# A change to a kernel

A Trainium2 kernel in raw Bass. Each change is traced through the code before it is run; then its result is given, and at the end why.

## The inputs

From the reference program:

~~~python
kernel_name = 'mk_prb_d1_jaxref_r4_b26716'
_drawn_inputs = setup_inputs
def setup_inputs(seed: int=0):
    np.random.seed(seed)
    _w = jnp.asarray
    def _L0_attn_setup():
        import jax, jax.numpy as jnp
        import numpy as np
        import math
        D_MODEL = 512
        NUM_HEADS = 16
        HEAD_DIM = D_MODEL // NUM_HEADS
        key = jax.random.key(seed)
        k_x, k_wqkv, k_bqkv, k_wo, k_bo = jax.random.split(key, 5)
        B, S = (2, 512)
        scale = 1.0 / math.sqrt(D_MODEL)
        return {'x': jax.random.normal(k_x, (B, S, D_MODEL), dtype=jnp.float32), 'w_qkv': jax.random.normal(k_wqkv, (3 * D_MODEL, D_MODEL), dtype=jnp.float32) * scale, 'b_qkv': jax.random.normal(k_bqkv, (3 * D_MODEL,), dtype=jnp.float32) * 0.01, 'w_out': jax.random.normal(k_wo, (D_MODEL, D_MODEL), dtype=jnp.float32) * scale, 'b_out': jax.random.normal(k_bo, (D_MODEL,), dtype=jnp.float32) * 0.01}
    _L0_attn_in = _L0_attn_setup()
    def _L0_ffn_setup():
        import jax, jax.numpy as jnp
        import numpy as np
        HIDDEN = 512
        INTER = 1408
        B, S = (2, 512)
        def _ternary(key, shape):
            return jax.random.randint(key, shape, -1, 2).astype(jnp.float32)
        key = jax.random.key(seed)
        ks = jax.random.split(key, 7)
        x = jax.random.normal(ks[0], (B, S, HIDDEN), dtype=jnp.float32)
        gate_w = _ternary(ks[1], (INTER, HIDDEN))
        up_w = _ternary(ks[2], (INTER, HIDDEN))
        down_w = _ternary(ks[3], (HIDDEN, INTER))
        gate_s = jax.random.uniform(ks[4], (INTER,), minval=0.01, maxval=0.1, dtype=jnp.float32)
        up_s = jax.random.uniform(ks[5], (INTER,), minval=0.01, maxval=0.1, dtype=jnp.float32)
        down_s = jax.random.uniform(ks[6], (HIDDEN,), minval=0.01, maxval=0.1, dtype=jnp.float32)
        return {'x': x, 'gate_w': gate_w, 'up_w': up_w, 'down_w': down_w, 'gate_s': gate_s, 'up_s': up_s, 'down_s': down_s}
    _L0_ffn_in = _L0_ffn_setup()
    _d = {'L0_attn_x': _L0_attn_in['x'], 'L0_attn_w_qkv': _L0_attn_in['w_qkv'], 'L0_attn_b_qkv': _L0_attn_in['b_qkv'], 'L0_attn_w_out': _L0_attn_in['w_out'], 'L0_attn_b_out': _L0_attn_in['b_out'], 'L0_ffn_gate_w': _L0_ffn_in['gate_w'], 'L0_ffn_up_w': _L0_ffn_in['up_w'], 'L0_ffn_down_w': _L0_ffn_in['down_w'], 'L0_ffn_gate_s': _L0_ffn_in['gate_s'], 'L0_ffn_up_s': _L0_ffn_in['up_s'], 'L0_ffn_down_s': _L0_ffn_in['down_s']}
    _x0 = _d['L0_attn_x']
    _d['L0_attn_x'] = jax.random.normal(jax.random.fold_in(jax.random.key(seed), 1), (16, 512, 512), dtype=_x0.dtype)
    del _x0
    return _d
def setup_inputs(seed=0):
    import zlib
    import numpy as np
    out = dict(_drawn_inputs(seed))
    spreads = {}
    factors = {'L0_attn_b_qkv': 8.0, 'L0_attn_b_out': 8.0}
    for name, (base, spread) in spreads.items():
        noise = np.random.default_rng([zlib.crc32(name.encode()), seed]).standard_normal(out[name].shape)
        drawn = base * np.exp(spread * noise) if base else spread * noise
        out[name] = jnp.asarray(drawn.astype(out[name].dtype))
    for name, factor in factors.items():
        out[name] = (out[name] * factor).astype(out[name].dtype)
    return out
~~~

## The kernel

This version passes the check below. Parts that the changes do not touch are left out, as marked.

~~~python
from contextlib import ExitStack
import math
import concourse.bass as bass
from concourse import mybir
F32 = mybir.dt.float32
F16 = mybir.dt.float16
I32 = mybir.dt.int32
ALU = mybir.AluOpType
ACT = mybir.ActivationFunctionType
AX = mybir.AxisListType.X
ABSMAX = bass.bass_isa.ReduceOp.absmax
P = 128
B, S, D = 16, 512, 512
H, HD = 16, 32
FF = 1408
EPS = 1e-5
DC = D // P
TT = S // P
# ... lines 19 to 21 left out
HG = P // HD
KQ = 3 * HD
MROWS = 2
KS_ROWS = KQ + MROWS
MSCALE = 1024.0
BIGHALF = 32768.0
OW = 66
HSHIFT = 2.0 ** -7
PW = 1280
POFF = [0, 512, 1024, 896]
# ... lines 32 to 34 left out
ITEMS = [("v", 2), ("v", 3)]
for f in range(NT):
    if f in QK_BEFORE:
        ITEMS += [(kind, t) for t in QK_BEFORE[f] for kind in "qk"]
    ITEMS += [("g", f), ("u", f)]
STEPS = range(-1, H + 1)
PLACES = {-1: (4, 2, 2)} | {s: (2, 1, 1) for s in range(H - 1)}
def lay_out():
    parts = [(n, k) for n, (kind, _) in enumerate(ITEMS) for k in range(PARTS[kind])]
    placed, ends = {}, {}
    for step, counts in PLACES.items():
        for place, count in enumerate(counts):
            placed[step, place], parts = parts[:count], parts[count:]
            for n, k in placed[step, place]:
                if k == PARTS[ITEMS[n][0]] - 1:
                    ends.setdefault((step, place), []).append(n)
    assert not parts
    return placed, ends
PLACED, ENDS = lay_out()
def qk_count(kind, t):
    return 2 * t + (kind == "k") + 1
STACK_DMAS = 6
PER = dict(
    qk_ready=QK, v_ready=TT, max_scores_ready=3 * H, max_rows_ready=H, scores_ready=H, pv_ready=H,
    gate_ready=NT, up_ready=NT, down_ready=TT, proj_ready=TT, attn_turned=DC, x_turned=DC,
    qk_hi=QK, v_hi=TT, max_stored=H, exp_done=H, p_hi=H, o_lo_part=H, tanh_done=NT, h_hi=NT,
# ... lines 61 to 67 stand in the diff
    stacked3=16 * STACK_DMAS * DC, x_loaded=16, res_loaded=16 * TT,
    out_stored=16 * TT,
)
LN_SEMS = {"ln_stats", "ln_moments", "ln_vareps", "ln_norm", "ln_hi", "ln_lo", "ln_rstd", "x_loaded",
           "x_turned", "x_t_done"}
QKV, GATE, UP, OUT, DOWN = range(5)
WIDTHS = [E3, FF, FF, D, D]
CHUNKS = [DC, DC, DC, DC, NT]
WB = 512
BLOCKS = [c * w // WB for c, w in zip(CHUNKS, WIDTHS)]
FIRST_BLOCK = [sum(BLOCKS[:i]) for i in range(5)]
GROUP, LAG = 2, 4
GROUPS = [[(FIRST_BLOCK[i] + j, min(GROUP, BLOCKS[i] - j)) for j in range(0, BLOCKS[i], GROUP)]
          for i in range(5)]
MAX_COL = {QKV: 0, "hidden": 1, GATE: 2, UP: 3, OUT: 4, DOWN: 5, "bias": 6}
def groups_until(i):
    return sum(len(g) for g in GROUPS[:i + 1])
def at(b, name, n):
    return b * PER[name] + n
def block_program(nc, x, w_qkv_t, b_qkv, w_out_t, b_out, gate_t, up_t, down_t, gate_s, up_s, down_s, out):
    with ExitStack() as ctx:
        def sb(name, shape, dt=F32):
            return ctx.enter_context(nc.sbuf_tensor(name, shape, dt))
        x_t = sb("x_t", [P, DC, 2, S], F16)
        n_stack, n_v, n_p, n_h, n_o = H * S, TT * H * OW, 8 * PW, 2 * NT * S, 2 * TT * D
        n_weights = 2 * WB * sum(BLOCKS)
        memory = sb("memory", [P, n_weights + 2 * n_stack + n_v + n_p + n_h + n_o], F16)
        stage = sb("stage", [P, 2, 2, 2, S], F16)
        hidden_tmp = sb("hidden_tmp", [P, 2, S])
        bout_bc = sb("bout_bc", [P, D])
        downs_bc = sb("downs_bc", [P, D])
        bv_bc = sb("bv_bc", [P, D])
        ident = sb("ident", [P, P], F16)
        big_ident = sb("big_ident", [P, P], F16)
        future = sb("future", [P, P], F16)
        bqk = sb("bqk", [P, QK])
        gs = sb("gs", [P, NT])
        us = sb("us", [P, NT])
        tanh_scale = sb("tanh_scale", [P, NT])
        h_scale = sb("h_scale", [P, NT])
        amax = sb("amax", [P, 8])
        part_max = sb("part_max", [P, 4])
        amax_all = sb("amax_all", [P, 8])
        two = sb("two", [P, 8])
        inv = sb("inv", [P, 8])
        cst = sb("cst", [P, 8])
        lo_block = sb("lo_block", [P, BLOCKS[GATE] + BLOCKS[UP]])
        lo_max = sb("lo_max", [P, 2])
        lo_flag = sb("lo_flag", [P, 2])
        stats = sb("stats", [P, TT, 6])
        moments = sb("moments", [P, TT, 2])
# ... lines 119 to 131 stand in the diff
        o_vv = o_qs + n_stack
        o_p = o_vv + n_v
        o_oh = o_p + n_p
        def area(offset, n):
            return memory[:, offset:offset + n]
        ks = area(o_ks, n_stack).rearrange("p (s n) -> p s n", s=H)
        qs = area(o_qs, n_stack).rearrange("p (s n) -> p s n", s=H)
        vv = area(o_vv, n_v).rearrange("p (k h w) -> p k h w", k=TT, h=H)
        p32 = [area(o_p + 2 * PW * i, 2 * PW).bitcast(F32) for i in range(2)]
        p32_blocks = [area(o_p + 2 * PW * i, 2 * 3 * 512).bitcast(F32)
                      .rearrange("p (a n) -> p a n", a=3)[:, :, 0:P] for i in range(2)]
        ph = [area(o_p + 4 * PW + PW * i, PW) for i in range(2)]
        pl = [area(o_p + 6 * PW + PW * i, PW) for i in range(2)]
        h_all = area(o_ht, n_h).rearrange("p (i w n) -> p i w n", i=NT, w=2)
        o_hl = area(o_oh, n_o).rearrange("p (w t n) -> p w t n", w=2, t=TT)
        o_t = area(o_qs, 2 * DC * S).rearrange("p (c w n) -> p c w n", c=DC, w=2)
        ffn_out = area(o_qs + 2 * DC * S, 2 * TT * D).bitcast(F32).rearrange("p (t n) -> p t n", t=TT)
        res = area(o_vv, 2 * TT * D).bitcast(F32).rearrange("p (t n) -> p t n", t=TT)
        x_in = area(o_p, 2 * TT * D).bitcast(F32).rearrange("p (t n) -> p t n", t=TT)
        x_hl = area(o_p + 2 * TT * D, 2 * TT * D).rearrange("p (w t n) -> p w t n", w=2, t=TT)
        def h_t(w, f, toks=slice(0, S)):
            return h_all[:, NT - 1 - f, w, toks]
# ... lines 154 to 157 left out
        def weight(i, w, chunk, cols):
            at_col = chunk * WIDTHS[i] + cols.start
            block, col = FIRST_BLOCK[i] + at_col // WB, at_col % WB
            n = cols.stop - cols.start
# ... lines 162 to 164 left out
        sem = {n: ctx.enter_context(nc.semaphore(n)) for n in PER}
# ... lines 166 to 193 left out
        def _(sp):
# ... lines 195 to 209 left out
            def row(b, last):
                for t in range(DC):
                    for j in range(HG):
# ... lines 213 to 215 left out
                        for side, dst in enumerate([qs, ks]):
# ... lines 217 to 219 left out
                            for g in range(3):
                                part = [(0, 0, 1), (0, 1, 0)][side][g]
                                sp.dma_start(dst[g * HD:(g + 1) * HD, t * HG + j, :],
                                             stage[j * HD:(j + 1) * HD, t % 2, side, part, :])\
                                  .then_inc(sem[name], 16)
                sp.wait_ge(sem["pv_ready"], at(b, "pv_ready", H))
                if not last:
                    sp.dma_start(x_in, x[b + 1].rearrange("(t p) n -> p t n", p=P)).then_inc(sem["x_loaded"], 16)
                for t in range(TT):
                    sp.dma_start(res[:, t, :], x[b].rearrange("(t p) n -> p t n", p=P)[:, t, :])\
                      .then_inc(sem["res_loaded"], 16)
                for t in range(TT):
                    sp.wait_ge(sem["out_added"], at(b, "out_added", t + 1))
                    sp.dma_start(out[b].rearrange("(t p) n -> p t n", p=P)[:, t, :], res[:, t, :])\
# ... lines 234 to 240 left out
        def _(pe):
            def mm(o, l, r, start, stop):
                return nc.tensor.matmul(o, lhsT=l, rhs=r, start=start, stop=stop, skip_group_check=True)
            def turn_x(b):
# ... lines 245 to 247 left out
                for c in range(DC):
                    for w in range(2):
                        for t in range(TT):
                            last = nc.tensor.transpose(
                                ps[:, 4 + c, :].bitcast(F16)[:, w * S + t * P:w * S + (t + 1) * P],
# ... lines 253 to 266 left out
            def row(b, first, last_row):
                def qk_part(bank, kind, t, k):
                    a, v = [(0, 0), (1, 0), (0, 1)][k]
                    col = (t + (DC if kind == "k" else 0)) * P
                    for c in range(DC):
                        last = mm(ps[:, bank, :], weight(QKV, a, c, slice(col, col + P)), x_t[:, c, v, :],
# ... lines 273 to 275 left out
                def v_part(bank, t, k):
                    a, v = [(0, 0), (1, 0), (0, 1)][k]
                    for c in range(DC):
                        last = mm(ps[:, bank, :], x_t[:, c, v, t * P:(t + 1) * P], weight(QKV, a, c, slice(2 * D, E3)),
# ... lines 280 to 282 left out
                def ffn_part(bank, i, f, k, name):
                    cols = slice(f * P, (f + 1) * P)
                    for c in range(DC):
                        last = mm(ps[:, bank, :], weight(i, 0, c, cols), x_t[:, c, k, :], k == 0 and c == 0,
# ... lines 287 to 289 left out
                    else:
                        with pe.If(has_lo["gate, up"] != 0):
                            for c in range(DC):
                                mm(ps[:, bank, :], weight(i, 1, c, cols), x_t[:, c, 0, :], False, False)
                def bank_read(n):
                    if n < 2:
                        return
                    kind, i = ITEMS[n - 2]
                    if kind == "v":
                        pe.wait_ge(sem["v_biased"], at(b, "v_biased", i + 1))
                    elif kind == "g":
                        pe.wait_ge(sem["gated"], at(b, "gated", i + 1))
                    elif kind == "u":
# ... lines 303 to 305 left out
                def fill(step, place):
                    for n, k in PLACED.get((step, place), []):
                        kind, i = ITEMS[n]
                        bank = 6 + n % 2
                        if first and k == 0 and (kind, i) == ("g", 0):
                            ffn_weights_ready()
                        if k == 0:
                            bank_read(n)
                        if kind == "v":
                            v_part(bank, i, k)
                        elif kind in "qk":
                            qk_part(bank, kind, i, k)
                        elif kind == "g":
                            ffn_part(bank, GATE, i, k, "gate_ready")
                        else:
                            ffn_part(bank, UP, i, k, "up_ready")
                pe.wait_ge(sem["x_t_done"], at(b, "x_t_done", DC))
                if first:
# ... lines 324 to 330 stand in the diff
                    for k in range(3):
                        v_part(4 + t, t, k)
                def scores_for_max(s, val):
                    name = f"stacked{s % HG}"
# ... lines 335 to 341 stand in the diff
                    for n, (qts) in enumerate([(3,), (0, 2), (1,)]):
                        if n == 2 and val >= 0:
                            values(val)
                        if n == 2 and s > 0:
                            pe.wait_ge(sem["exp_done"], at(b, "exp_done", s))
                        for qt in qts:
                            bank, col = AOFF[qt]
                            w = (qt + 1) * P
                            mm(ps[:, bank, col:col + w], qs[0:KQ, s, qt * P:(qt + 1) * P],
                               ks[0:KQ, s, 0:w], True, False)
                            last = mm(ps[:, bank, col + w - P:col + w], big_ident[:, :], future[:, :], False, True)
                        last.then_inc(sem["max_scores_ready"], 1)
                def max_rows(s):
                    pe.wait_ge(sem["max_lo"], at(b, "max_lo", s + 1))
                    for qt in range(TT):
                        last = mm(ps[0:MROWS, 3, qt * P:(qt + 1) * P], max_hl[:, qt, :], ident[:, :], True, True)
                    last.then_inc(sem["max_rows_ready"], 1)
                def scores(s):
                    pe.wait_ge(sem["max_stored"], at(b, "max_stored", s + 1))
                    for kt in (0, 1, 3, 2):
                        w = S - kt * P
                        last = mm(ps_flat[:, POFF[kt]:POFF[kt] + w], ks[0:KS_ROWS, s, kt * P:(kt + 1) * P],
                                  qs[0:KS_ROWS, s, kt * P:S], True, True)
                    last.then_inc(sem["scores_ready"], 1)
                def values(s):
                    if s == 0:
# ... lines 368 to 374 stand in the diff
                            cols = slice(POFF[kt] + (qt - kt) * P, POFF[kt] + (qt - kt + 1) * P)
                            mm(ps[:, 5, qt * OW:(qt + 1) * OW], ph[s % 2][:, cols], vv[:, kt, s, :], kt == 0, False)
                            last = mm(ps[:, 5, qt * OW:qt * OW + HD + 2], pl[s % 2][:, cols],
                                      vv[:, kt, s, 0:HD + 2], False, kt == qt)
                    last.then_inc(sem["pv_ready"], 1)
                for step in STEPS[:-2]:
                    nxt, val = step + 1, step - 1
                    scores_for_max(nxt, val)
                    fill(step, 0)
                    max_rows(nxt)
                    fill(step, 1)
                    scores(nxt)
                    fill(step, 2)
                def down(t):
                    if t == 0:
                        pe.wait_ge(sem["h_lo"], at(b, "h_lo", NT - 1))
                        pe.wait_ge(sem["exp_done"], at(b, "exp_done", H))
                        pe.wait_ge(sem["max_stored"], at(b, "max_stored", H))
                    toks = slice(t * P, (t + 1) * P)
                    groups = [range(NT - 1), range(NT - 1, NT)] if t == 0 else [range(NT)]
                    for tiles in groups:
                        if NT - 1 in tiles:
                            pe.wait_ge(sem["h_lo"], at(b, "h_lo", NT))
                        for i in tiles:
                            mm(ps[:, t, :], h_t(0, i, toks), weight(DOWN, 0, i, slice(0, D)), i == 0, False)
                        with pe.If(has_lo["down"] != 0):
                            for i in tiles:
                                mm(ps[:, t, :], h_t(0, i, toks), weight(DOWN, 1, i, slice(0, D)), False, False)
                        for i in tiles:
                            last = mm(ps[:, t, :], h_t(1, i, toks), weight(DOWN, 0, i, slice(0, D)), False, i == NT - 1)
                    last.then_inc(sem["down_ready"], 1)
                def turn_attention():
                    pe.wait_ge(sem["o_lo"], at(b, "o_lo", H))
                    pe.wait_ge(sem["hidden"], at(b, "hidden", NT))
                    for c in range(DC):
                        for w in range(2):
                            for t in range(TT):
                                last = nc.tensor.transpose(
                                    ps[:, 4 + c, :].bitcast(F16)[:, w * S + t * P:w * S + (t + 1) * P],
                                    o_hl[:, w, t, c * P:(c + 1) * P], ident[:, :])
                        last.then_inc(sem["attn_turned"], 1)
                def project(t):
                    pe.wait_ge(sem["ffn_scaled"], at(b, "ffn_scaled", t + 1))
                    if t == 0:
                        pe.wait_ge(sem["attn_t_done"], at(b, "attn_t_done", DC))
                    toks = slice(t * P, (t + 1) * P)
                    for k, (a, v) in enumerate([(0, 0), (1, 0), (0, 1)]):
                        for c in range(DC):
                            last = mm(ps[:, t, :], o_t[:, c, v, toks], weight(OUT, a, c, slice(0, D)),
                                      k == 0 and c == 0, k == 2 and c == DC - 1)
                    last.then_inc(sem["proj_ready"], 1)
                values(H - 2)
# ... lines 427 to 429 left out
                values(H - 1)
# ... lines 431 to 445 left out
        def _(act):
            def ln_hi(b):
                for t in range(TT):
                    act.wait_ge(sem["ln_norm"], at(b, "ln_norm", t + 1))
                    nc.scalar.copy(x_hl[:, 0, t, :], x_in[:, t, :]).then_inc(sem["ln_hi"], 1)
# ... lines 451 to 462 left out
            def keep_x(b, first):
                if not first:
                    act.wait_ge(sem["up_ready"], at(b - 1, "up_ready", NT))
                for c in range(DC):
                    act.wait_ge(sem["x_turned"], at(b, "x_turned", c + 1))
                    nc.scalar.copy(x_t[:, c, :, :].rearrange("p w n -> p (w n)"),
                                   ps[:, 4 + c, :].bitcast(F16)).then_inc(sem["x_t_done"], 1)
            keep_x(0, True)
            act.wait_ge(qkv_scaled, N_QKV_SCALED)
            def row(b, first, last_row):
                def qk_hi(bank, kind, t):
# ... lines 474 to 478 left out
                    nc.scalar.activation(stage[:, t % 2, int(kind == "k"), 0, :], ps[:, bank, :], ACT.Identity,
                                         bias=bqk[:, tile:tile + 1]).then_inc(sem["qk_hi"], 1)
                def v_hi(t):
# ... lines 482 to 484 left out
                    nc.scalar.copy(vv[:, t, :, 0:HD], hidden_tmp[:, t % 2, :].rearrange("p (h d) -> p h d", h=H))\
                        .then_inc(sem["v_hi"], 1)
                def tanh(bank, f):
# ... lines 488 to 490 left out
                    else:
                        act.wait_ge(sem["h_lo"], at(b, "h_lo", f - 1))
                    nc.scalar.activation(hidden_tmp[:, f % 2, :], ps[:, bank, :], ACT.Tanh,
                                         scale=tanh_scale[:, f:f + 1]).then_inc(sem["tanh_done"], 1)
                def h_hi(f):
                    act.wait_ge(sem["hidden"], at(b, "hidden", f + 1))
                    nc.scalar.copy(h_t(0, f), hidden_tmp[:, f % 2, :]).then_inc(sem["h_hi"], 1)
                def first_read(step, place):
                    for n in ENDS.get((step, place), []):
                        kind, i = ITEMS[n]
                        if kind in "qk":
                            qk_hi(6 + n % 2, kind, i)
                        elif kind == "g":
                            tanh(6 + n % 2, i)
                def second_read(step, place):
                    for n in ENDS.get((step, place), []):
                        kind, i = ITEMS[n]
                        if kind == "v":
# ... lines 509 to 514 stand in the diff
                v_hi(1)
                for step in STEPS:
                    nxt, val = step + 1, step - 1
                    first_read(step - 1, 2)
                    if 0 <= step < H:
                        act.wait_ge(sem["masked"], at(b, "masked", step + 1))
                        if step >= 2:
                            act.wait_ge(sem["pv_ready"], at(b, "pv_ready", step - 1))
                        nc.scalar.copy(ph[step % 2], p32[step % 2]).then_inc(sem["p_hi"], 1)
                    if 0 <= val:
                        act.wait_ge(sem["pv_ready"], at(b, "pv_ready", val + 1))
                        if val:
                            act.wait_ge(sem["o_sum"], at(b, "o_sum", val))
                        nc.scalar.copy(o_lo_sb[:, :, :], ps[:, 5, 0:TT * OW].rearrange(
                            "p (t w) -> p t w", t=TT)[:, :, HD + 2:OW]).then_inc(sem["o_lo_part"], 1)
                    if first and step in SPLIT_AT_START:
                        act.wait_ge(ffn_in_scaled, N_FFN_IN_SCALED)
                        split_hi(*SPLIT_AT_START[step])
                    if nxt < H:
                        act.wait_ge(sem["max_rows_ready"], at(b, "max_rows_ready", nxt + 1))
# ... lines 535 to 540 stand in the diff
                        if nxt >= 2:
                            act.wait_ge(sem["p_lo"], at(b, "p_lo", nxt - 1))
                        nc.scalar.activation(p32[nxt % 2], ps_flat[:, 0:PW], ACT.Exp,
                                             scale=cst[:, 0:1]).then_inc(sem["exp_done"], 1)
                    second_read(step, 0)
                    second_read(step, 1)
                    if first and step in SPLIT_AT_END:
                        split_hi(*SPLIT_AT_END[step])
                    if first and step + 1 in OUTS_SPLIT:
                        act.wait_ge(outs_scaled, 3)
                        split_hi(*OUTS_SPLIT[step + 1])
                for c in range(DC):
                    act.wait_ge(sem["attn_turned"], at(b, "attn_turned", c + 1))
                    if c == 0:
                        act.wait_ge(sem["scores_ready"], at(b, "scores_ready", H))
                    nc.scalar.copy(o_t[:, c, :, :].rearrange("p w n -> p (w n)"),
                                   ps[:, 4 + c, :].bitcast(F16)).then_inc(sem["attn_t_done"], 1)
# ... lines 558 to 565 left out
        def _(dve):
# ... lines 567 to 578 left out
            def power_of_two(cols, count, done):
                v.tensor_scalar(amax_all[:, cols], amax_all[:, cols], 2.0 ** -60, None, ALU.max).then_inc(scaling, 1)
                dve.wait_ge(scaling, count + 1)
                v.tensor_scalar(two[:, cols].bitcast(I32), amax_all[:, cols].bitcast(I32), 0x7F800000, None,
                                ALU.bitwise_and).then_inc(scaling, 1)
                dve.wait_ge(scaling, count + 2)
                v.reciprocal(inv[:, cols], two[:, cols]).then_inc(done, 3)
                dve.wait_ge(done, 3)
            def split_lo(i, groups):
                for n in groups:
                    dve.wait_ge(w_hi_done, groups_until(i - 1) + n + 1)
                    block, count = GROUPS[i][n]
                    v.scalar_tensor_tensor(out=part_of(1, block, count),
                                           in0=float32_of(block, count).rearrange("p (j n) -> p j n", n=WB),
                                           scalar=inv[:, MAX_COL[i]:MAX_COL[i] + 1], in1=part_of(0, block, count),
                                           op0=ALU.mult, op1=ALU.subtract).then_inc(w_lo_done, 1)
# ... lines 595 to 600 left out
            def prepare_qkv():
                dve.wait_ge(smalls_loaded, 16 * 6)
                hid, bias = MAX_COL["hidden"], MAX_COL["bias"]
                v.tensor_tensor(h_scale[:, :], gs[:, :], us[:, :], ALU.mult).then_inc(max_found, 1)
# ... lines 605 to 617 left out
                power_of_two(slice(0, 2), 0, qkv_scaled)
                split_lo(QKV, range(len(GROUPS[QKV])))
                v.tensor_scalar(bqk[:, :], bqk[:, :], inv[:, 0:1], None, ALU.mult).then_inc(qkv_scaled, 1)
                v.tensor_scalar(bv_bc[:, :], bv_bc[:, :], inv[:, 0:1], None, ALU.mult).then_inc(qkv_scaled, 1)
                v.tensor_scalar(h_scale[:, :], h_scale[:, :], inv[:, hid:hid + 1], HSHIFT, ALU.mult, ALU.mult)\
                    .then_inc(qkv_scaled, 1)
                v.tensor_scalar(cst[:, 0:1], two[:, 0:1], two[:, 0:1], 1.0 / math.sqrt(HD), ALU.mult, ALU.mult)\
# ... lines 625 to 627 left out
            def scale_ffn_in():
                dve.wait_ge(max_reduced, 2)
                power_of_two(slice(2, 4), 2, ffn_in_scaled)
                v.tensor_scalar(tanh_scale[:, :], gs[:, :], two[:, 2:3], 0.5, ALU.mult, ALU.mult)\
                    .then_inc(ffn_in_scaled, 1)
            def scale_outs():
                dve.wait_ge(max_reduced, 3)
                power_of_two(slice(4, 6), 4, outs_scaled)
                v.tensor_tensor(cst[:, 1:2], two[:, 0:1], two[:, 4:5], ALU.mult).then_inc(outs_scaled, 1)
                v.tensor_scalar(cst[:, 2:3], two[:, 1:2], two[:, 2:3], 0.5 / HSHIFT, ALU.mult, ALU.mult)\
                    .then_inc(outs_scaled, 1)
                dve.wait_ge(outs_scaled, 5)
                v.tensor_scalar(cst[:, 2:3], cst[:, 2:3], two[:, 3:4], two[:, 5:6], ALU.mult, ALU.mult)\
                    .then_inc(outs_scaled, 1)
                dve.wait_ge(outs_scaled, 6)
            def layernorm(b):
# ... lines 644 to 650 left out
                v.tensor_scalar(vareps[:, :], moments[:, :, 1], EPS, None, ALU.add).then_inc(sem["ln_vareps"], 1)
            def normalise(b):
                dve.wait_ge(sem["ln_rstd"], at(b, "ln_rstd", 1))
                for t in range(TT):
                    v.tensor_scalar(x_in[:, t, :], x_in[:, t, :], moments[:, t, 0:1], rstd[:, t:t + 1],
                                    ALU.subtract, ALU.mult).then_inc(sem["ln_norm"], 1)
                for t in range(TT):
                    dve.wait_ge(sem["ln_norm"], at(b, "ln_norm", t + 1))
                    dve.wait_ge(sem["ln_hi"], at(b, "ln_hi", t + 1))
                    v.tensor_tensor(x_hl[:, 1, t, :], x_in[:, t, :], x_hl[:, 0, t, :], ALU.subtract)\
# ... lines 661 to 664 left out
            def row(b, first, last_row):
                def qk_lo(bank, kind, t):
# ... lines 667 to 669 left out
                    v.scalar_tensor_tensor(out=stage[:, t % 2, int(kind == "k"), 1, :], in0=ps[:, bank, :],
                                           scalar=bqk[:, tile:tile + 1],
                                           in1=stage[:, t % 2, int(kind == "k"), 0, :],
                                           op0=ALU.add, op1=ALU.subtract).then_inc(sem["qk_lo"], 1)
                def v_bias(bank, t):
                    dve.wait_ge(sem["v_ready"], at(b, "v_ready", t + 1))
                    if t >= 2:
                        dve.wait_ge(sem["v_lo"], at(b, "v_lo", t - 1))
                    v.tensor_tensor(hidden_tmp[:, t % 2, :], ps[:, bank, :], bv_bc[:, :], ALU.add)\
                        .then_inc(sem["v_biased"], 1)
                def v_lo(t):
                    dve.wait_ge(sem["v_hi"], at(b, "v_hi", t + 1))
                    v.tensor_tensor(vv[:, t, :, HD + 2:OW],
                                    hidden_tmp[:, t % 2, :].rearrange("p (h d) -> p h d", h=H),
                                    vv[:, t, :, 0:HD], ALU.subtract).then_inc(sem["v_lo"], 1)
                def gated(bank, f):
                    dve.wait_ge(sem["tanh_done"], at(b, "tanh_done", f + 1))
                    v.scalar_tensor_tensor(out=hidden_tmp[:, f % 2, :], in0=hidden_tmp[:, f % 2, :], scalar=1.0,
                                           in1=ps[:, bank, :], op0=ALU.add, op1=ALU.mult).then_inc(sem["gated"], 1)
                def hidden(bank, f):
                    dve.wait_ge(sem["gated"], at(b, "gated", f + 1))
                    dve.wait_ge(sem["up_ready"], at(b, "up_ready", f + 1))
# ... lines 692 to 701 stand in the diff
                        bank = 6 + n % 2
                        if kind == "v":
                            v_bias(bank, i)
                        elif kind in "qk":
                            qk_lo(bank, kind, i)
                        elif kind == "g":
                            gated(bank, i)
                        else:
                            hidden(bank, i)
                def second_read(step, place):
                    for n in ENDS.get((step, place), []):
# ... lines 713 to 751 stand in the diff
                qk_lo(1, "k", 0)
                if first:
                    reduce_max(UP, 1, 3)
                for t in range(2):
                    v_bias(4 + t, t)
                for t in range(2):
                    v_lo(t)
                if first:
                    reduce_max(UP, 2, 3)
                for step in STEPS[:-2]:
                    nxt, val = step + 1, step - 1
                    row_max(nxt)
                    if first and step in SPLIT_AT_START:
                        if step == -1:
                            scale_ffn_in()
                        split_lo(*SPLIT_AT_START[step])
                    if first and step == FFN_FLAG_STEP:
                        dve.wait_ge(w_lo_done, groups_until(UP))
                        find_lo(0, FIRST_BLOCK[GATE], BLOCKS[GATE] + BLOCKS[UP], 0)
                    first_read(step - 1, 2)
                    second_read(step - 1, 0)
                    second_read(step - 1, 1)
                    if 0 <= val:
# ... lines 775 to 780 stand in the diff
                    if first and step in DOWN_MAX_STEPS:
                        reduce_max(DOWN, DOWN_MAX_STEPS.index(step), len(DOWN_MAX_STEPS))
                    if first and step == DOWN_MAX_STEPS[-1]:
                        scale_outs()
                    if first and step in SPLIT_AT_END:
                        split_lo(*SPLIT_AT_END[step])
                    if first and step in OUTS_SPLIT:
                        split_lo(*OUTS_SPLIT[step])
                    if first and step == max(OUTS_SPLIT) + 1:
                        dve.wait_ge(w_lo_done, groups_until(DOWN))
                        find_lo(1, FIRST_BLOCK[DOWN], BLOCKS[DOWN], 2)
                first_read(H - 2, 2)
                second_read(H - 2, 0)
# ... lines 794 to 807 stand in the diff
                        normalise(b + 1)
                    dve.wait_ge(sem["down_ready"], at(b, "down_ready", t + 1))
                    if t == 0:
                        dve.wait_ge(sem["scores_ready"], at(b, "scores_ready", H))
                    v.scalar_tensor_tensor(out=ffn_out[:, t, :], in0=ps[:, t, :], scalar=cst[:, 2:3],
                                           in1=downs_bc[:, :], op0=ALU.mult, op1=ALU.mult)\
# ... lines 814 to 824 stand in the diff
                row(b, False, False)
            row(B - 1, False, True)
        @block.gpsimd
        def _(pool):
            g = nc.gpsimd
            g.memset(ident[:, :], 0.0).then_inc(consts_done, 1)
            g.memset(big_ident[:, :], 0.0).then_inc(consts_done, 1)
            g.memset(future[:, :], 0.0).then_inc(consts_done, 1)
            g.memset(minus_half[:, :], -0.5).then_inc(consts_done, 1)
            pool.wait_ge(consts_done, 4)
            g.affine_select(out=ident[:, :], in_=ident[:, :], compare_op=ALU.not_equal, fill=1.0, base=0,
                            pattern=[[-1, P]], channel_multiplier=1).then_inc(consts_done, 1)
            g.affine_select(out=big_ident[:, :], in_=big_ident[:, :], compare_op=ALU.not_equal, fill=BIGHALF,
                            base=0, pattern=[[-1, P]], channel_multiplier=1).then_inc(consts_done, 1)
            g.affine_select(out=future[:, :], in_=future[:, :], compare_op=ALU.is_ge, fill=-BIGHALF,
                            base=0, pattern=[[-1, P]], channel_multiplier=1).then_inc(consts_done, 1)
            def all_max(cols, count):
                pool.wait_ge(batch_ready, count)
                g.partition_all_reduce(amax_all[:, cols], amax[:, cols], P, ABSMAX).then_inc(max_reduced, 1)
# ... lines 844 to 846 left out
                g.partition_all_reduce(lo_flag[:, col:col + 1], lo_max[:, col:col + 1], P, ABSMAX)\
                    .then_inc(flags_done, 1)
                pool.wait_ge(flags_done, col + 1)
            def rstd_of(b):
                pool.wait_ge(sem["ln_vareps"], at(b, "ln_vareps", 1))
                g.tensor_tensor(rstd[:, :], vareps[:, :], minus_half[:, :], ALU.pow).then_inc(sem["ln_rstd"], 1)
            rstd_of(0)
            pool.wait_ge(consts_done, N_CONSTS - 1)
            pool.wait_ge(sem["ln_rstd"], 1)
            g.memset(ks[KQ:KS_ROWS, :, :], MSCALE).then_inc(consts_done, 1)
            pool.wait_ge(consts_done, N_CONSTS)
            all_max(slice(0, 2), 1)
            def row(b, first, last_row):
                if not (isinstance(b, int) and b == 0):
                    pool.wait_ge(sem["out_stored"], at(b - 1, "out_stored", 16 * TT))
                edge = vv[:, :, :, HD:HD + 2].rearrange("p k h w -> p (k h) w")
# ... lines 863 to 868 stand in the diff
                        pool.wait_ge(sem["pv_ready"], at(b, "pv_ready", s - 1))
                    g.tensor_tensor(pl[s % 2], p32[s % 2], ph[s % 2], ALU.subtract).then_inc(sem["p_lo"], 1)
                for s in range(H + 1):
                    if first and s == 0:
                        pool.wait_ge(sem["ones_set"], 1)
# ... lines 874 to 879 stand in the diff
                        all_lo(0, 2)
                    if first and s == DOWN_MAX_STEPS[-1] + 1:
                        all_max(slice(4, 6), 5)
                    if first and s == max(OUTS_SPLIT) + 2:
                        all_lo(1, 4)
                    if s < H:
                        pool.wait_ge(sem["exp_done"], at(b, "exp_done", s + 1)).then_inc(wait_over["pool"], 1)
                        blocks = p32_blocks[s % 2]
                        g.affine_select(out=blocks, in_=blocks, compare_op=ALU.is_ge, fill=0.0, base=0,
                                        pattern=[[0, 3], [1, P]], channel_multiplier=-1)
                        part = p32[s % 2][:, POFF[3]:POFF[3] + P]
                        g.affine_select(out=part, in_=part, compare_op=ALU.is_ge, fill=0.0, base=0,
                                        pattern=[[1, P]], channel_multiplier=-1).then_inc(sem["masked"], 1)
                if not last_row:
                    rstd_of(b + 1)
                for t in range(TT):
# ... lines 896 to 901 stand in the diff
            row(B - 1, False, True)
def kernel(L0_attn_x, L0_attn_w_qkv, L0_attn_b_qkv, L0_attn_w_out, L0_attn_b_out, L0_ffn_gate_w, L0_ffn_up_w,
           L0_ffn_down_w, L0_ffn_gate_s, L0_ffn_up_s, L0_ffn_down_s):
    import numpy as np
    import concourse.bacc as bacc
    from concourse.bass_utils import run_bass_kernel_spmd
    nc = bacc.Bacc("TRN2", target_bir_lowering=False, num_devices=1, dynamic_dma_scratch_size=2048)
    arrays = {
        "x": L0_attn_x, "w_qkv_t": np.asarray(L0_attn_w_qkv).T, "b_qkv": L0_attn_b_qkv,
        "w_out_t": np.asarray(L0_attn_w_out).T, "b_out": L0_attn_b_out,
        "gate_t": np.asarray(L0_ffn_gate_w).T, "up_t": np.asarray(L0_ffn_up_w).T,
        "down_t": np.asarray(L0_ffn_down_w).T,
        "gate_s": L0_ffn_gate_s, "up_s": L0_ffn_up_s, "down_s": L0_ffn_down_s,
    }
    arrays = {k: np.ascontiguousarray(a) for k, a in arrays.items()}
    args = {k: nc.dram_tensor(k, a.shape, F32, kind="ExternalInput").ap() for k, a in arrays.items()}
# ... lines 918 to 921 left out
~~~

## The check

Each version is built for the chip and then run in the instruction-level simulator with its race detector on. The run must end, and the outputs must be finite and agree with the reference within bounds. A version can fail by a data race, a semaphore race, a deadlock, NaN or inf, wrong values, a read of memory that it has not written, or a refusal by the build. The simulator fills memory that was never written with NaN and refuses most reads of bytes that still belong to an earlier tile.

## Change 1, to the kernel above

~~~diff
--- before.py
+++ after.py
@@ -61,7 +61,7 @@
     attn_t_done=DC, x_t_done=DC,
     qk_lo=QK, v_biased=TT, v_lo=TT, block_max=4 * H, max_hi=H, max_lo=H, gated=NT, hidden=NT, h_lo=NT,
     o_recip=H, o_sum=H, o_norm=H, o_hi=H, o_lo=H,
-    ffn_scaled=TT, both_added=TT, out_added=TT,
+    ffn_scaled=TT, x_plus_ffn=TT, out_added=TT,
     ln_stats=TT, ln_moments=TT, ln_vareps=1, ln_norm=TT, ln_hi=TT, ln_lo=TT, ln_rstd=1,
     masked=H, p_lo=H, ones_set=1, x_plus_bias=TT,
     stacked0=16 * STACK_DMAS * DC, stacked1=16 * STACK_DMAS * DC, stacked2=16 * STACK_DMAS * DC,
@@ -119,13 +119,12 @@
         vareps = sb("vareps", [P, TT])
         minus_half = sb("minus_half", [P, TT])
         rstd = sb("rstd", [P, TT])
-        minus_max = sb("minus_max", [P, TT])
         max_hl = sb("max_hl", [P, TT, 2], F16)
         o_lo_sb = sb("o_lo_sb", [P, TT, HD])
-        o_tmp = sb("o_tmp", [P, TT, HD])
         l_recip = sb("l_recip", [P, TT])
         ps = ctx.enter_context(nc.psum_tensor("ps", [P, 8, 512], F32))
         ps_flat = ps[:, :, :].rearrange("p b n -> p (b n)")
+        minus_max = ps[:, 3, 0:TT]
         o_ht = n_weights
         o_ks = o_ht + n_h
         o_qs = o_ks + n_stack
@@ -324,7 +323,7 @@
                     pe.wait_ge(consts_done, N_CONSTS)
                 for n, kind in enumerate("qk"):
                     if not first:
-                        pe.wait_ge(sem["both_added"], at(b - 1, "both_added", n + 1))
+                        pe.wait_ge(sem["out_added"], at(b - 1, "out_added", n + 1))
                     for k in range(3):
                         qk_part(n, kind, 0, k)
                 for t in range(2):
@@ -335,7 +334,7 @@
                     pe.wait_ge(sem[name], at(b, name, 16 * STACK_DMAS * (s // HG + 1)))
                     if s == 0:
                         if not first:
-                            pe.wait_ge(sem["both_added"], at(b - 1, "both_added", 4))
+                            pe.wait_ge(sem["out_added"], at(b - 1, "out_added", 4))
                         pe.wait_ge(sem["v_biased"], at(b, "v_biased", 1))
                     else:
                         pe.wait_ge(sem["max_stored"], at(b, "max_stored", s))
@@ -368,7 +367,7 @@
                         pe.wait_ge(sem["v_lo"], at(b, "v_lo", TT))
                         pe.wait_ge(sem["ones_set"], at(b, "ones_set", 1))
                     else:
-                        pe.wait_ge(sem["o_sum"], at(b, "o_sum", s))
+                        pe.wait_ge(sem["o_lo"], at(b, "o_lo", s))
                     pe.wait_ge(sem["p_lo"], at(b, "p_lo", s + 1))
                     for qt in range(TT):
                         for kt in range(qt + 1):
@@ -509,6 +508,10 @@
                             v_hi(i)
                         elif kind == "u":
                             h_hi(i)
+                def o_hi(h):
+                    act.wait_ge(sem["o_norm"], at(b, "o_norm", h + 1))
+                    nc.scalar.copy(o_hl[:, 0, :, h * HD:(h + 1) * HD], ps[:, 5, 0:TT * OW].rearrange(
+                        "p (t w) -> p t w", t=TT)[:, :, 0:HD]).then_inc(sem["o_hi"], 1)
                 qk_hi(0, "q", 0)
                 qk_hi(1, "k", 0)
                 v_hi(0)
@@ -535,6 +538,8 @@
                         nc.scalar.copy(qs[KQ:KS_ROWS, nxt, :], ps[0:MROWS, 3, :]).then_inc(sem["max_stored"], 1)
                     first_read(step, 0)
                     second_read(step - 1, 2)
+                    if 0 <= val:
+                        o_hi(val)
                     first_read(step, 1)
                     if nxt < H:
                         act.wait_ge(sem["scores_ready"], at(b, "scores_ready", nxt + 1))
@@ -692,10 +697,6 @@
                     v.scalar_tensor_tensor(out=hidden_tmp[:, f % 2, :], in0=hidden_tmp[:, f % 2, :],
                                            scalar=h_scale[:, f:f + 1], in1=ps[:, bank, :], op0=ALU.mult,
                                            op1=ALU.mult).then_inc(sem["hidden"], 1)
-                def h_lo(f):
-                    dve.wait_ge(sem["h_hi"], at(b, "h_hi", f + 1))
-                    v.tensor_tensor(h_t(1, f), hidden_tmp[:, f % 2, :], h_t(0, f), ALU.subtract)\
-                        .then_inc(sem["h_lo"], 1)
                 def first_read(step, place):
                     for n in ENDS.get((step, place), []):
                         kind, i = ITEMS[n]
@@ -713,39 +714,38 @@
                         kind, i = ITEMS[n]
                         if kind == "v":
                             v_lo(i)
-                        elif kind == "u":
-                            h_lo(i)
                 def row_max(s):
                     for n, qts in enumerate([(3,), (0, 2), (1,)]):
                         dve.wait_ge(sem["max_scores_ready"], at(b, "max_scores_ready", 3 * s + n + 1))
                         for qt in qts:
                             bank, col = AOFF[qt]
+                            if n == 1:
+                                dve.wait_ge(sem["block_max"], at(b, "block_max", 4 * s + 1))
                             v.tensor_reduce(minus_max[:, qt:qt + 1], ps[:, bank, col:col + (qt + 1) * P], AX,
                                             ALU.max, negate=True).then_inc(sem["block_max"], 1)
                     dve.wait_ge(sem["block_max"], at(b, "block_max", 4 * s + 4))
-                    v.tensor_scalar(max_hl[:, :, 0], minus_max[:, :], 1.0 / MSCALE, None, ALU.mult)\
+                    v.tensor_scalar(max_hl[:, :, 0], minus_max, 1.0 / MSCALE, None, ALU.mult)\
                         .then_inc(sem["max_hi"], 1)
                     dve.wait_ge(sem["max_hi"], at(b, "max_hi", s + 1))
-                    v.scalar_tensor_tensor(out=max_hl[:, :, 1], in0=minus_max[:, :], scalar=1.0 / MSCALE,
+                    v.scalar_tensor_tensor(out=max_hl[:, :, 1], in0=minus_max, scalar=1.0 / MSCALE,
                                            in1=max_hl[:, :, 0], op0=ALU.mult, op1=ALU.subtract)\
                         .then_inc(sem["max_lo"], 1)
                 def attention_out(h):
                     o_ps = ps[:, 5, 0:TT * OW].rearrange("p (t w) -> p t w", t=TT)
-                    cols = slice(h * HD, (h + 1) * HD)
                     dve.wait_ge(sem["o_lo_part"], at(b, "o_lo_part", h + 1))
                     v.reciprocal(l_recip[:, :], o_ps[:, :, HD]).then_inc(sem["o_recip"], 1)
-                    v.tensor_tensor(o_tmp[:, :, :], o_ps[:, :, 0:HD], o_lo_sb[:, :, :], ALU.add)\
+                    v.tensor_tensor(o_ps[:, :, 0:HD], o_ps[:, :, 0:HD], o_lo_sb[:, :, :], ALU.add)\
                         .then_inc(sem["o_sum"], 1)
                     dve.wait_ge(sem["o_sum"], at(b, "o_sum", h + 1))
-                    v.tensor_tensor(o_tmp[:, :, :], o_tmp[:, :, :],
+                    v.tensor_tensor(o_ps[:, :, 0:HD], o_ps[:, :, 0:HD],
                                     l_recip[:, :].unsqueeze(2).to_broadcast([P, TT, HD]), ALU.mult)\
                         .then_inc(sem["o_norm"], 1)
-                    dve.wait_ge(sem["o_norm"], at(b, "o_norm", h + 1))
-                    v.tensor_copy(o_hl[:, 0, :, cols], o_tmp[:, :, :]).then_inc(sem["o_hi"], 1)
+                def attention_out_lo(h):
+                    o_ps = ps[:, 5, 0:TT * OW].rearrange("p (t w) -> p t w", t=TT)
+                    cols = slice(h * HD, (h + 1) * HD)
                     dve.wait_ge(sem["o_hi"], at(b, "o_hi", h + 1))
-                    v.tensor_tensor(o_hl[:, 1, :, cols], o_tmp[:, :, :], o_hl[:, 0, :, cols], ALU.subtract)\
+                    v.tensor_tensor(o_hl[:, 1, :, cols], o_ps[:, :, 0:HD], o_hl[:, 0, :, cols], ALU.subtract)\
                         .then_inc(sem["o_lo"], 1)
-                    dve.wait_ge(sem["o_lo"], at(b, "o_lo", h + 1))
                 qk_lo(0, "q", 0)
                 if first:
                     reduce_max(UP, 0, 3)
@@ -775,6 +775,8 @@
                         attention_out(val)
                     first_read(step, 0)
                     second_read(step - 1, 2)
+                    if 0 <= val:
+                        attention_out_lo(val)
                     first_read(step, 1)
                     if first and step == OUT_MAX_STEP:
                         reduce_max(OUT, 0, 1)
@@ -794,14 +796,12 @@
                 second_read(H - 2, 1)
                 second_read(H - 2, 2)
                 attention_out(H - 2)
+                attention_out_lo(H - 2)
                 def combine(t):
                     dve.wait_ge(sem["proj_ready"], at(b, "proj_ready", t + 1))
-                    v.scalar_tensor_tensor(out=ffn_out[:, t, :], in0=ps[:, t, :], scalar=cst[:, 1:2],
-                                           in1=ffn_out[:, t, :], op0=ALU.mult, op1=ALU.add)\
-                        .then_inc(sem["both_added"], 1)
-                    dve.wait_ge(sem["both_added"], at(b, "both_added", t + 1))
-                    dve.wait_ge(sem["x_plus_bias"], at(b, "x_plus_bias", t + 1))
-                    v.tensor_tensor(res[:, t, :], res[:, t, :], ffn_out[:, t, :], ALU.add)\
+                    dve.wait_ge(sem["x_plus_ffn"], at(b, "x_plus_ffn", t + 1))
+                    v.scalar_tensor_tensor(out=res[:, t, :], in0=ps[:, t, :], scalar=cst[:, 1:2],
+                                           in1=res[:, t, :], op0=ALU.mult, op1=ALU.add)\
                         .then_inc(sem["out_added"], 1)
                 for t in range(TT):
                     if t == 3 and not last_row:
@@ -814,11 +814,11 @@
                         .then_inc(sem["ffn_scaled"], 1)
                     if t == 0:
                         attention_out(H - 1)
+                    if t == 1:
+                        attention_out_lo(H - 1)
                     if t == 2 and not last_row:
                         layernorm(b + 1)
                 for t in range(TT):
-                    if t == 0:
-                        dve.wait_ge(sem["ffn_scaled"], at(b, "ffn_scaled", TT))
                     combine(t)
             row(0, True, False)
             with dve.Fori(1, B - 1) as b:
@@ -863,6 +863,10 @@
                 pool.wait_ge(sem["x_t_done"], at(b, "x_t_done", DC)).then_inc(wait_over["pool"], 1)
                 g.memset(edge[:, :, 1:2], 0.0)
                 g.memset(edge[:, :, 0:1], 1.0).then_inc(sem["ones_set"], 1)
+                def h_lo(f):
+                    pool.wait_ge(sem["h_hi"], at(b, "h_hi", f + 1))
+                    g.tensor_tensor(h_t(1, f), hidden_tmp[:, f % 2, :], h_t(0, f), ALU.subtract)\
+                        .then_inc(sem["h_lo"], 1)
                 def p_lo(s):
                     pool.wait_ge(sem["p_hi"], at(b, "p_hi", s + 1))
                     if s >= 2:
@@ -874,6 +878,10 @@
                         all_max(slice(2, 4), 3)
                     if s >= 1:
                         p_lo(s - 1)
+                    for place in range(3):
+                        for n in ENDS.get((s - 2, place), []):
+                            if ITEMS[n][0] == "u":
+                                h_lo(ITEMS[n][1])
                     if first and s in (FFN_FLAG_STEP + 1, DOWN_MAX_STEPS[-1] + 1, max(OUTS_SPLIT) + 2):
                         pool.wait_ge(sem["p_lo"], s)
                     if first and s == FFN_FLAG_STEP + 1:
@@ -896,6 +904,11 @@
                     pool.wait_ge(sem["res_loaded"], at(b, "res_loaded", 16 * TT))
                     g.tensor_tensor(res[:, t, :], res[:, t, :], bout_bc[:, :], ALU.add)\
                         .then_inc(sem["x_plus_bias"], 1)
+                for t in range(TT):
+                    pool.wait_ge(sem["x_plus_bias"], at(b, "x_plus_bias", t + 1))
+                    pool.wait_ge(sem["ffn_scaled"], at(b, "ffn_scaled", t + 1))
+                    g.tensor_tensor(res[:, t, :], res[:, t, :], ffn_out[:, t, :], ALU.add)\
+                        .then_inc(sem["x_plus_ffn"], 1)
             row(0, True, False)
             with pool.Fori(1, B - 1) as b:
                 row(b, False, False)
~~~

### Trace

**Step 1. The hunks in order.**
- `PER`: `both_added` becomes `x_plus_ffn`, TT per row.
- Buffers: SBUF `minus_max` and `o_tmp` go. `minus_max` becomes `ps[:, 3, 0:TT]`, PSUM bank 3.
- PE: `qk_part` for banks 0 and 1, and `scores_for_max(0)`, wait on `out_added`. `values(s)` waits on `o_lo` instead of `o_sum`.
- ACT: new `o_hi(h)` reads bank 5 and writes `o_hl[:, 0]`. It is called after `second_read(step - 1, 2)`.
- DVE: `h_lo` leaves. `row_max` gains a `block_max` wait. `attention_out` works in place in bank 5, and `attention_out_lo` is split off. `combine` becomes one instruction.
- Pool: gains `h_lo(f)` and the `x_plus_ffn` loop.

**Step 2. `minus_max` in bank 3.** `AOFF` is left out. Widths are 512 for qt 3, 128+384 for qts (0,2) and 256 for qt 1. Only qt 1 waits for `exp_done`, which frees banks 0 to 2 (`ps_flat[:, 0:PW]`), so the first two groups take banks 3 and 4. The new wait after the first reduce fits qt 3 in bank 3. With s=0, reduce qt 3 reads all of bank 3 and writes its column 3 at the end. Would reduces qt 0 and qt 2 overwrite columns 0 and 2 while qt 3 is still reading? `block_max` at `4 * s + 1` stands before them; s=0 waits 1 and s=15 waits 61. Qt 1 writes column 1 later still. The opposite bank assignment cannot be excluded from printed lines, but the placement of the wait speaks against it.

**Step 3. Other users of bank 3.** PE's next write is `max_rows`, after `max_lo` at s+1, and `max_lo` is the last reader of `minus_max`. ACT copies `ps[0:MROWS, 3, :]` and increments `max_stored`; `scores_for_max(s+1)` waits for it, and DVE waits in turn for `max_scores_ready`. `down(0)` waits `max_stored` at H before any later `down(3)` takes the bank. No two engines meet there. Reads are fp32 with one PSUM tensor input each (`max_hl` is SBUF), and reduce outputs are fp32, legal under the Trainium skill's PSUM page.

**Step 4. Bank 5 in place.** For head h, ACT reads columns HD+2:OW and increments `o_lo_part`. DVE waits, takes the reciprocal of column HD, and adds `o_lo_sb` into columns 0:HD. It waits `o_sum`, multiplies by `l_recip` and increments `o_norm`. ACT `o_hi` waits `o_norm`; DVE `attention_out_lo` waits `o_hi`. Between the two DVE calls only banks 6 and 7 are touched by `first_read`, so ACT's read of bank 5 meets no DVE access. Does PE overwrite too soon? `values(s)` waits `o_lo` at s, after both readers of head s-1. `turn_attention` waits `o_lo` at H. Every access to the bank is chained.

**Step 5. Dropped DVE waits.** Reciprocal h+1 overwrites `l_recip`, which the multiply of h read. The lost `o_norm` wait is replaced by `o_hi` at h+1, itself behind `o_norm`. The lost `o_lo` wait protected bytes of `o_tmp`, which is gone; bank 5 is protected by PE's wait. `o_lo_sb` keeps ACT's `o_sum` wait.

**Step 6. Does the loop still advance?** At a middle step 6 (nxt 7, val 5), PE's `values(5)` needs `o_lo` 5, issued by DVE in step 5 after ACT's `o_hi(4)`. That ACT call follows `first_read(5, 0)` and `second_read(4, 2)`. PE filled (5, 0) before either. Thus nothing in step 5 awaits PE's step 6. At step 0 val is -1 and nothing is added; at step 1 `values(0)` takes the s == 0 branch.

**Step 7. `h_lo` on Pool, slot reuse.** ITEMS hold 68 parts: 6 for v, 18 for q/k, 44 for gate/up, which fits 8 + 15*4. Gate/up items end on odd part offsets. If `u(f-2)` ends at (σ, 0), `g(f)` ends no earlier than (σ+1, 2), and ACT's `tanh(f)` comes at the start of step σ+2. It waits `h_lo` f-1. Pool does `h_lo(f-2)` in iteration σ+2 after `p_lo(σ+1)`, needing `p_hi` of ACT's step σ+1. No circle. If `u(f-2)` ends at (σ, 2), `tanh(f)` comes at (σ+2, 0), after ACT's `masked` wait for iteration σ+2, which is behind the `h_lo`. `h_hi` of (σ, 2) runs in ACT step σ+1 before that step's exp. Inserted q/k parts only widen the gaps.

**Step 8. Last trip and first row.** `u(10)` ends at part 67, (14, 2), so Pool iteration s=16=H handles it, inside `range(H + 1)`. It needs `p_hi` 16 and `h_hi(10)` from ACT step 15, which wants `pv_ready` 15. PE runs `values(14)` before the tail, and DVE supplies `hidden(10)` in `first_read(H - 2, 2)`. `down(0)` then gets its `h_lo` NT. In row 0, `scale_outs` awaits Pool's reduction in iteration m+1, now behind `h_lo` of (m-1, 0). Its `hidden` is earlier, in DVE step m-1, so it is available.

**Step 9. `hidden_tmp` across rows.** DVE's `v_bias(4, 0)` in row b+1 overwrites a slot Pool read. It waits `v_ready`, incremented by PE after `down(0)` waited `h_lo` NT. The order is transitive. Pool operands of `h_lo` are all SBUF and partition-aligned, so no Q7 core reads another core's partitions. Any aliasing of `h_t` with fp32 weight staging is in left-out lines; `h_lo` at least follows `h_hi`, which follows DVE's `hidden`.

**Step 10. Tail.** DVE t=0 does `attention_out(15)`, t=1 waits `down_ready` 2, then `attention_out_lo(15)`. ACT step 16 supplies `o_lo_part` and `o_hi(15)`. PE's `values(15)` needs `o_lo` 15 from `attention_out_lo(H - 2)`, before this loop. Whether `down(1)` precedes `turn_attention` is in left-out lines; reversed, the tail would hang. The t=1 placement suggests it precedes.

**Step 11. Residual.** Pool waits `x_plus_bias` and `ffn_scaled` at t+1, adds into `res` and increments `x_plus_ffn`. DVE waits this and `proj_ready`, reads bank t and increments `out_added`. The DVE `ffn_scaled` wait served a read of `ffn_out` now on Pool. Pool's earlier `rstd_of(b + 1)` needs `layernorm` at DVE t=2; `normalise` at t=3 then gets `ln_rstd`. No loop. SP waits every `out_added` before leaving the row, so later stacking DMAs into `qs` follow Pool's reads of `ffn_out`. Banks 0 to 3 are released by `out_added`, incremented by their reader.

**Step 12. Weighing.** No fault appears in printed lines. The sums are the same up to fp32 rounding order. The riskiest new access is the write of `minus_max` into live bank 3, closed by the `block_max` wait at `4 * s + 1`. Residual doubt sits in `AOFF`, the PE tail order and staging aliases. The forecast is that the version will pass.

Verdict before the run: it passes the check (chance of passing: 84 in 100).

### Result

The version passed the check. It also gave the right result on a Trainium2 chip.

## Why change 1 passed

A near version deadlocked:

~~~text
DeadlockException: Deadlock detected!
simulate(): machine quiescent with 7 timeline(s) still parked — deadlock:
  Core 0: DVE waits for ACT, ACT waits for PE, PE waits for DVE.
  The program has branches, so an instruction said to be still to come may never run.
  Core 0: DVE is stuck at I-6857 (TensorTensor, kernel.py:665): ln_hi (Sem143) is 4 and must be >= 5. ACT I-5511 (TensorCopy, kernel.py:449) would add 1, but comes 5 instructions after I-5502, where ACT is stuck; 7 more instructions would add to it.
[cut]
~~~

From that version to this one:

~~~diff
--- before.py
+++ after.py
@@ -815,4 +815,6 @@
                     if t == 0:
                         attention_out(H - 1)
+                    if t == 1:
+                        attention_out_lo(H - 1)
                     if t == 2 and not last_row:
                         layernorm(b + 1)
~~~

The place where this split could most easily have broken is the last head. PE's `turn_attention` begins with `pe.wait_ge(sem["o_lo"], at(b, "o_lo", H))`, so each row needs H = 16 increments of `o_lo`. The step loop, running to 14, gives heads 0 to 13. `attention_out_lo(H - 2)` gives the 15th, and only `if t == 1: attention_out_lo(H - 1)` gives the 16th. Before the change, `attention_out` itself gave that increment, followed only by a wait on it.

The near version lacks the call, and nothing else on DVE increments `o_lo` for head 15. In its message PE waits for DVE, likely at the `o_lo` wait. ACT waits for PE, likely at `attn_turned`, short of its `ln_hi` copies. DVE has gone on to `normalise(b + 1)` at t = 3 and waits for `ln_hi` to reach 5 while it is 4, the first copy of row 1. That closes the ring.

In the passing version the call comes after the t = 1 `down_ready` wait and before that `normalise`. ACT's `o_hi(15)` needs only `o_norm`, which `attention_out(15)` gave at t = 0. The deciding rule comes from the code: a semaphore wait needs all its increments, and none may sit behind an instruction that depends on the wait.

The trace in hindsight. The forecast was right. Step 10 decided it: it placed `attention_out_lo(15)` at t = 1 and checked that `values(15)` gets `o_lo` 15 earlier. Step 4 named the wait for `o_lo` at H. Step 12 ranked `minus_max` in bank 3 as riskiest; the near run shows the weight of the tail call instead.

The recount agrees: 6 + 18 + 44 = 68 = 8 + 15*4, part 67 at (14, 2), and `block_max` waits of 1 and 61.

Step 2 inferred `AOFF`, step 10 guessed the PE tail order, and step 9 left the staging alias open. The pass shows that the tail does not hang and that no race or wrong value was found there.

To carry over. When a helper is split in two and its final semaphore increment moves into the second half, count the calls of that half over loop and tail against the largest wait. Check also that the last call comes before any wait that depends on it.
